# Expert phase: loading the second-layer biases together with each expert's weights

A Trainium2 kernel in raw Bass, reviewed for correctness before it was run.

## The reference

~~~python
import numpy as np
import jax
import jax.numpy as jnp
def _softmax(x, axis=-1):
    return jax.nn.softmax(x, axis=axis)
def _gelu(x):
    return jax.nn.gelu(x, approximate=True)
def _silu(x):
    return jax.nn.silu(x)
def _sigmoid(x):
    return jax.nn.sigmoid(x)
def _layernorm(x, axis=-1, eps=1e-05):
    m = jnp.mean(x, axis=axis, keepdims=True)
    v = jnp.var(x, axis=axis, keepdims=True)
    return (x - m) / jnp.sqrt(v + eps)
def _scatter_add(tgt, idx, src, axis=0):
    return tgt.at[idx].add(src)
def _segment_sum(src, seg, n):
    return jax.ops.segment_sum(src, seg, n)
kernel_name = 'mk_gps_d1_gnn_r32_6e814c'
def setup_inputs(seed: int=0):
    np.random.seed(seed)
    _w = jnp.asarray
    def _rec_inputs():
        import jax
        import jax.numpy as jnp
        _gk = jax.random.key(seed)
        x = -0.0003713 + 1 * jax.random.normal(jax.random.fold_in(_gk, 1), (3125, 256), jnp.float32)
        src = jax.random.randint(jax.random.fold_in(_gk, 2), (50000,), 0, 3125, jnp.int32)
        dst = jnp.minimum((3125 * jax.random.uniform(jax.random.fold_in(_gk, 3), (50000,)) ** 2.0).astype(jnp.int32), 99999)
        _o = jnp.argsort(dst, stable=True)
        src = src[_o]
        dst = dst[_o]
        return (x, src, dst)
    x, src, dst = _rec_inputs()
    def _L0_gnn_setup():
        import jax, jax.numpy as jnp
        import numpy as np
        N_NODES, IN_DIM, HID, OUT_DIM, H, E = (50000, 256, 256, 256, 8, 12500)
        NEG_SLOPE = 0.2
        LN_EPS = 1e-05
        key = jax.random.key(seed)
        ks = jax.random.split(key, 8)
        s = 1.0 / np.sqrt(IN_DIM)
        return {'x': jax.random.normal(ks[0], (N_NODES, IN_DIM), jnp.float32), 'edge_index': jax.random.randint(ks[1], (2, E), 0, N_NODES, jnp.int64), 'W': jax.random.normal(ks[2], (H, IN_DIM, HID), jnp.float32) * s, 'att_src': jax.random.normal(ks[3], (H, HID), jnp.float32) * s, 'att_dst': jax.random.normal(ks[4], (H, HID), jnp.float32) * s, 'bias_gat': jnp.zeros((H, HID), jnp.float32), 'gate_weights': jnp.ones((H,), jnp.float32) / H, 'ln_gamma': jnp.ones((HID,), jnp.float32), 'ln_beta': jnp.zeros((HID,), jnp.float32), 'Wo': jax.random.normal(ks[5], (OUT_DIM, HID), jnp.float32) * (1.0 / np.sqrt(HID)), 'bo': jnp.zeros((OUT_DIM,), jnp.float32)}
    _L0_gnn_all = _L0_gnn_setup()
    _L0_gnn_in = {k: v for k, v in _L0_gnn_all.items() if k in ('W', 'att_src', 'att_dst', 'bias_gat', 'gate_weights', 'ln_gamma', 'ln_beta', 'Wo', 'bo')}
    del _L0_gnn_all
    def _L0_mix_setup():
        import jax, jax.numpy as jnp
        import numpy as np
        EPS_NORM = 1e-06
        EPS_ATTN = 1e-06
        HEADS = 8
        def rmsnorm(x, w):
            ms = jnp.mean(x * x, axis=-1, keepdims=True)
            return w * (x * jax.lax.rsqrt(ms + EPS_NORM))
        def linear_attention(x, w_qkv, w_out, b_out):
            B, N, D = x.shape
            hd = D // HEADS
            qkv = (x @ w_qkv).reshape(B, N, 3, HEADS, hd)
            q, k, v = (qkv[:, :, 0], qkv[:, :, 1], qkv[:, :, 2])
            q = jax.nn.elu(q) + 1.0
            k = jax.nn.elu(k) + 1.0
            kv = jnp.einsum('bnhd,bnhm->bhdm', k, v)
            z = 1.0 / (jnp.einsum('bnhd,bhd->bnh', q, k.sum(axis=1)) + EPS_ATTN)
            out = jnp.einsum('bnhd,bhdm,bnh->bnhm', q, kv, z)
            out = out.reshape(B, N, D)
            return out @ w_out + b_out
        key = jax.random.key(seed)
        ks = jax.random.split(key, 4)
        B, N, D = (16, 256, 256)
        x = jax.random.normal(ks[0], (B, N, D), dtype=jnp.float32)
        w_norm1 = jnp.ones((D,), dtype=jnp.float32)
        w_qkv = jax.random.normal(ks[1], (D, 3 * D), dtype=jnp.float32) * 0.02
        w_out = jax.random.normal(ks[2], (D, D), dtype=jnp.float32) * 0.02
        b_out = jnp.zeros((D,), dtype=jnp.float32)
        w_norm2 = jnp.ones((D,), dtype=jnp.float32)
        return {'x': x, 'w_norm1': w_norm1, 'w_qkv': w_qkv, 'w_out': w_out, 'b_out': b_out, 'w_norm2': w_norm2}
    _L0_mix_all = _L0_mix_setup()
    _L0_mix_in = {k: v for k, v in _L0_mix_all.items() if k in ('w_norm1', 'w_qkv', 'w_out', 'b_out', 'w_norm2')}
    del _L0_mix_all
    def _L0_ffn_setup():
        import jax, jax.numpy as jnp
        import numpy as np
        B, S, H, F, E, K = (8, 128, 256, 512, 16, 2)
        EPS = 1e-05
        key = jax.random.key(seed)
        ks = jax.random.split(key, 9)
        sc = 0.02
        return {'x': jax.random.normal(ks[0], (B, S, H), dtype=jnp.float32), 'gate_w': jax.random.normal(ks[1], (H, E), dtype=jnp.float32) * sc, 'gate_b': jnp.zeros((E,), dtype=jnp.float32), 'w1': jax.random.normal(ks[2], (E, H, F), dtype=jnp.float32) * sc, 'b1': jnp.zeros((E, F), dtype=jnp.float32), 'w2': jax.random.normal(ks[3], (E, F, H), dtype=jnp.float32) * sc, 'b2': jnp.zeros((E, H), dtype=jnp.float32), 'gamma': jnp.ones((H,), dtype=jnp.float32), 'beta': jnp.zeros((H,), dtype=jnp.float32)}
    _L0_ffn_all = _L0_ffn_setup()
    _L0_ffn_in = {k: v for k, v in _L0_ffn_all.items() if k in ('gate_w', 'gate_b', 'w1', 'b1', 'w2', 'b2', 'gamma', 'beta')}
    del _L0_ffn_all
    return {'x': x, 'src': src, 'dst': dst, 'L0_gnn_W': _L0_gnn_in['W'], 'L0_gnn_att_src': _L0_gnn_in['att_src'], 'L0_gnn_att_dst': _L0_gnn_in['att_dst'], 'L0_gnn_bias_gat': _L0_gnn_in['bias_gat'], 'L0_gnn_gate_weights': _L0_gnn_in['gate_weights'], 'L0_gnn_ln_gamma': _L0_gnn_in['ln_gamma'], 'L0_gnn_ln_beta': _L0_gnn_in['ln_beta'], 'L0_gnn_Wo': _L0_gnn_in['Wo'], 'L0_gnn_bo': _L0_gnn_in['bo'], 'L0_mix_w_norm1': _L0_mix_in['w_norm1'], 'L0_mix_w_qkv': _L0_mix_in['w_qkv'], 'L0_mix_w_out': _L0_mix_in['w_out'], 'L0_mix_b_out': _L0_mix_in['b_out'], 'L0_mix_w_norm2': _L0_mix_in['w_norm2'], 'L0_ffn_gate_w': _L0_ffn_in['gate_w'], 'L0_ffn_gate_b': _L0_ffn_in['gate_b'], 'L0_ffn_w1': _L0_ffn_in['w1'], 'L0_ffn_b1': _L0_ffn_in['b1'], 'L0_ffn_w2': _L0_ffn_in['w2'], 'L0_ffn_b2': _L0_ffn_in['b2'], 'L0_ffn_gamma': _L0_ffn_in['gamma'], 'L0_ffn_beta': _L0_ffn_in['beta']}
def reference(x, src, dst, L0_gnn_W, L0_gnn_att_src, L0_gnn_att_dst, L0_gnn_bias_gat, L0_gnn_gate_weights, L0_gnn_ln_gamma, L0_gnn_ln_beta, L0_gnn_Wo, L0_gnn_bo, L0_mix_w_norm1, L0_mix_w_qkv, L0_mix_w_out, L0_mix_b_out, L0_mix_w_norm2, L0_ffn_gate_w, L0_ffn_gate_b, L0_ffn_w1, L0_ffn_b1, L0_ffn_w2, L0_ffn_b2, L0_ffn_gamma, L0_ffn_beta):
    import jax
    import jax.numpy as jnp
    def _L0_gnn_ref(x, edge_index, W, att_src, att_dst, bias_gat, gate_weights, ln_gamma, ln_beta, Wo, bo):
        import jax, jax.numpy as jnp
        import numpy as np
        N_NODES, IN_DIM, HID, OUT_DIM, H, E = (50000, 256, 256, 256, 8, 12500)
        NEG_SLOPE = 0.2
        LN_EPS = 1e-05
        N = x.shape[0]
        D = W.shape[2]
        loops = jnp.arange(N, dtype=edge_index.dtype)
        src = jnp.concatenate([edge_index[0], loops])
        dst = jnp.concatenate([edge_index[1], loops])
        h = jnp.einsum('nf,hfd->hnd', x, W)
        a_s = jnp.einsum('hnd,hd->hn', h, att_src)
        a_d = jnp.einsum('hnd,hd->hn', h, att_dst)
        e = jax.nn.leaky_relu(a_s[:, src] + a_d[:, dst], NEG_SLOPE)
        gw = jax.nn.softmax(gate_weights)
        def head_step(acc, xs):
            h_h, e_h, g_h = xs
            m = jax.ops.segment_max(e_h, dst, num_segments=N)
            ex = jnp.exp(e_h - m[dst])
            den = jax.ops.segment_sum(ex, dst, num_segments=N)
            alpha = ex / den[dst]
            out = jax.ops.segment_sum(h_h[src] * alpha[:, None], dst, num_segments=N)
            return (acc + g_h * out, None)
        agg, _ = jax.lax.scan(head_step, jnp.zeros((N, D), x.dtype), (h, e, gw))
        agg = agg + gw @ bias_gat
        res = agg + x[:, :D]
        mu = jnp.mean(res, axis=-1, keepdims=True)
        var = jnp.var(res, axis=-1, keepdims=True)
        ln = ln_gamma * (res - mu) * jax.lax.rsqrt(var + LN_EPS) + ln_beta
        return ln @ Wo.T + bo
    def _L0_mix_ref(x, w_norm1, w_qkv, w_out, b_out, w_norm2):
        import jax, jax.numpy as jnp
        import numpy as np
        EPS_NORM = 1e-06
        EPS_ATTN = 1e-06
        HEADS = 8
        def rmsnorm(x, w):
            ms = jnp.mean(x * x, axis=-1, keepdims=True)
            return w * (x * jax.lax.rsqrt(ms + EPS_NORM))
        def linear_attention(x, w_qkv, w_out, b_out):
            B, N, D = x.shape
            hd = D // HEADS
            qkv = (x @ w_qkv).reshape(B, N, 3, HEADS, hd)
            q, k, v = (qkv[:, :, 0], qkv[:, :, 1], qkv[:, :, 2])
            q = jax.nn.elu(q) + 1.0
            k = jax.nn.elu(k) + 1.0
            kv = jnp.einsum('bnhd,bnhm->bhdm', k, v)
            z = 1.0 / (jnp.einsum('bnhd,bhd->bnh', q, k.sum(axis=1)) + EPS_ATTN)
            out = jnp.einsum('bnhd,bhdm,bnh->bnhm', q, kv, z)
            out = out.reshape(B, N, D)
            return out @ w_out + b_out
        h = x + linear_attention(rmsnorm(x, w_norm1), w_qkv, w_out, b_out)
        return h + rmsnorm(h, w_norm2)
    def _L0_ffn_ref(x, gate_w, gate_b, w1, b1, w2, b2, gamma, beta):
        import jax, jax.numpy as jnp
        import numpy as np
        B, S, H, F, E, K = (8, 128, 256, 512, 16, 2)
        EPS = 1e-05
        gate_logits = x @ gate_w + gate_b
        topk_vals, topk_idx = jax.lax.top_k(gate_logits, K)
        topk_w = jax.nn.softmax(topk_vals, axis=-1)
        h = jax.nn.relu(jnp.einsum('bsh,ehf->bsef', x, w1) + b1)
        expert_out = jnp.einsum('bsef,efh->bseh', h, w2) + b2
        sel = jnp.take_along_axis(expert_out, topk_idx[:, :, :, None], axis=2)
        moe = jnp.sum(topk_w[..., None] * sel, axis=2)
        y = x + moe
        mu = jnp.mean(y, axis=-1, keepdims=True)
        var = jnp.var(y, axis=-1, keepdims=True)
        return (y - mu) / jnp.sqrt(var + EPS) * gamma + beta
    edge_index = jnp.stack([src, dst])
    xn = _layernorm(x, axis=-1)
    x = x + _L0_gnn_ref(xn, edge_index, L0_gnn_W, L0_gnn_att_src, L0_gnn_att_dst, L0_gnn_bias_gat, L0_gnn_gate_weights, L0_gnn_ln_gamma, L0_gnn_ln_beta, L0_gnn_Wo, L0_gnn_bo) + _L0_mix_ref(xn[None], L0_mix_w_norm1, L0_mix_w_qkv, L0_mix_w_out, L0_mix_b_out, L0_mix_w_norm2)[0]
    x = x + _L0_ffn_ref(_layernorm(x, axis=-1)[None], L0_ffn_gate_w, L0_ffn_gate_b, L0_ffn_w1, L0_ffn_b1, L0_ffn_w2, L0_ffn_b2, L0_ffn_gamma, L0_ffn_beta)[0]
    return x
_drawn_inputs = setup_inputs
def setup_inputs(seed=0):
    import zlib
    import numpy as np
    out = dict(_drawn_inputs(seed))
    spreads = {'L0_gnn_bias_gat': (0.0, 0.698),
     'L0_gnn_gate_weights': (0.125, 0.6),
     'L0_gnn_ln_gamma': (1.0, 0.2),
     'L0_gnn_ln_beta': (0.0, 0.1),
     'L0_gnn_bo': (0.0, 0.1),
     'L0_mix_w_norm1': (1.0, 0.6),
     'L0_mix_b_out': (0.0, 0.1),
     'L0_mix_w_norm2': (1.0, 0.2),
     'L0_ffn_gate_b': (0.0, 0.481),
     'L0_ffn_b1': (0.0, 0.8),
     'L0_ffn_b2': (0.0, 0.454),
     'L0_ffn_gamma': (1.0, 0.2),
     'L0_ffn_beta': (0.0, 0.338)}
    factors = {'L0_gnn_att_dst': 7.148,
     'L0_mix_w_qkv': 8.0,
     'L0_mix_w_out': 8.0,
     'L0_ffn_w1': 3.815,
     'L0_ffn_w2': 3.042}
    for name, (base, spread) in spreads.items():
        noise = np.random.default_rng([zlib.crc32(name.encode()), seed]).standard_normal(out[name].shape)
        drawn = base * np.exp(spread * noise) if base else spread * noise
        out[name] = jnp.asarray(drawn.astype(out[name].dtype))
    for name, factor in factors.items():
        out[name] = (out[name] * factor).astype(out[name].dtype)
    return out
~~~

## The kernel before

This version passed the check below.

Parts that the change does not touch are left out, as marked.

~~~python
from contextlib import ExitStack
import concourse.bass as bass
from concourse import mybir
P = 128
N, D, H = 3125, 256, 8
KD = D // P
NT = -(-N // P)
NP = NT * P
LAST = N - (NT - 1) * P
NE = 50000
CHUNKS = -(-NE // P)
DW = P // H
WINDOWS = -(-N // DW)
STEPS = CHUNKS + WINDOWS - 1
G, HG = 16, 8
GROUPS = -(-STEPS // G)
SJ = -(-(GROUPS * G) // P)
SP_ = SJ * P
ONE, AS = D, D + 1
RW = 272
DST_PAD = 4080
RING, FLY, LEAD, AHEAD = 55, 4, 96, 2
PARTS = 4
HP = HG // PARTS
TAB = 20
BIG = 1e30
QH = 8
HD = D // QH
E, F, FK = 16, 512, 512 // P
TILES = (2 * N + E * (P - 1)) // P
SLOTS = TILES * P
PART = NP + P
REC = 2 * E + 4
LN_EPS, RMS_EPS, ATT_EPS = 1e-5, 1e-6, 1e-6
F32 = mybir.dt.float32
I32, U32 = mybir.dt.int32, mybir.dt.uint32
ALU = mybir.AluOpType
ACT = mybir.ActivationFunctionType
AX = mybir.AxisListType
ds = bass.ds
class Count:
# ... lines 42 to 47 left out
    def then(self, tiles, n=1):
        return Count(self.sem, n, self.at(tiles - 1))
def wait(eng, count, t, k=None):
    v = count.at(t, k)
    if not isinstance(v, int) or v > 0:
        eng.wait_ge(count.sem, v)
def pipeline(eng, n, stages, U=2, extra=2, between=None):
    L = max(lag for lag, _ in stages)
# ... lines 56 to 62 left out
    if between:
        between()
    with eng.Fori(0, turns) as i:
        for u in range(U):
            for lag, stage in stages:
# ... lines 68 to 74 left out
def tile(T, t, lo, hi):
    return T[:, t, lo:hi] if isinstance(t, int) else T[:, ds(t, 1), lo:hi].rearrange("p t f -> p (t f)")
def col(T, t, n=1):
    return T[:, t * n:t * n + n] if isinstance(t, int) else T[:, ds(t * n, n)]
def row(T, t):
    return T[t * P:(t + 1) * P, :] if isinstance(t, int) else T[ds(t * P, P), :]
def at_row(ap):
    return bass.IndirectOffsetOnAxis(ap=ap, axis=0)
class Line:
    def __init__(self, sem):
        self.sem, self.n = sem, 0
    def on(self, eng):
        self.eng = eng
        return self
    def do(self, ins):
        ins.then_inc(self.sem, 1)
        self.n += 1
        self.eng.wait_ge(self.sem, self.n)
class Loads:
    def __init__(self, sem):
        self.sem, self.n = sem, 0
    def expect(self, n):
        self.n += n
    def wait(self, eng, but=0):
        eng.wait_ge(self.sem, 16 * (self.n - but))
def build(nc, a, out):
    with ExitStack() as top:
        def dram(name, shape, dt=F32):
            return nc.dram_tensor(name, shape, dt, kind="Internal").ap()
        def sb(name, shape, dt=F32, ctx=top):
            return ctx.enter_context(nc.sbuf_tensor(name, shape, dt))
        def ps(ctx, name, shape=(P, 512)):
            return ctx.enter_context(nc.psum_tensor(name, list(shape), F32))
        def sem(name):
            return top.enter_context(nc.semaphore(name))
# ... lines 110 to 164 left out
        with ExitStack() as ctx:
# ... lines 166 to 184 left out
            W = sb("W", [P, KD, H, D], ctx=ctx)
            attT = sb("attT", [P, KD, H, 2], ctx=ctx)
            WT = sb("WT", [P, KD, H, KD, P], ctx=ctx)
            wq = sb("wq", [P, KD, 3 * D + 2 * H], ctx=ctx)
            V = wq[:, :, 3 * D:3 * D + 2 * H]
# ... lines 190 to 220 left out
            with nc.Block() as block:
                @block.sync
                def _(sp):
# ... lines 224 to 240 left out
                    def store_flags(t, c, r):
                        if isinstance(t, int) and 7 <= t < 7 + SJ:
                            j = t - 7
                            sp.wait_ge(flagged, 1)
# ... lines 245 to 264 left out
                def _(act):
# ... lines 266 to 268 left out
                    act.dma_start(wn1[:, :], a["mix_w_norm1"][:, :]).then_inc(s_wq, 16)
                    act.dma_start(gw[:, :], a["gate_weights"].partition_broadcast(P)).then_inc(s_wq, 16)
                    for j in range(2 * H):
                        k, h = j // H, j % H
# ... lines 273 to 302 left out
                    def qTs(t, c, r):
                        wait(act, qT_ps, t)
                        act.activation(qT[:, :, t * P:(t + 1) * P] if isinstance(t, int) else qT[:, :, ds(t * P, P)],
                                       pq[:, 0:D].rearrange("p (k f) -> p k f", k=KD), ACT.Copy).then_inc(qT_sb.sem, 1)
                    pipeline(act, NT, [(3, qTs), (0, copies), (1, exps), (1, vs)])
                @block.tensor
                def _(pe):
# ... lines 310 to 318 left out
                    for j in range(2 * H):
                        k, h = j // H, j % H
                        if h % 2 == 0 and j >= 8:
                            pe.wait_ge(a_wq, j // 2 - 3)
                        for d in range(KD):
# ... lines 324 to 352 left out
                    def kv(t, c, r):
                        wait(pe, qk_sb, t)
                        wait(pe, v_sb, t)
                        first, last = isinstance(t, int) and t == 0, isinstance(t, int) and t == NT - 1
                        m = LAST if last else P
                        for g in range(KD):
                            mm = pe.matmul(pK[:, g, :], qk[0:m, c, D + g * P:D + (g + 1) * P], vv[0:m, c, g, :],
                                           start=first and g == 0, stop=last, skip_group_check=True)
                        mm.then_inc(kv_done.sem, 1)
                        wait(pe, qT_sb, t - 1)
# ... lines 363 to 373 left out
                def _(dve):
# ... lines 375 to 480 left out
                    FIRST = 3
                    def tables(t, c, r):
                        if isinstance(t, int) and FIRST <= t < FIRST + len(parts):
                            parts[t - FIRST]()
                    pipeline(dve, NT, [(0, norm), (2, elu), (0, tables)], extra=FIRST + len(parts) - 2)
                    dve.wait_ge(a_gw, 1)
                    line.do(dve.reciprocal(gmx[:, 1:2], gmx[:, 1:2]))
# ... lines 488 to 503 left out
        MW = HG * (H + 1)
        top_rows = dram("top_rows", (GROUPS * G, DW * MW + H + 1))
        with ExitStack() as ctx:
# ... lines 507 to 574 left out
            UPTO, CHAIN, AFTER, CARRY, TOP, LESS, SCALE, KEEP, LASTS = range(1, 10)
# ... lines 576 to 587 left out
            with nc.Block() as block:
                @block.gpsimd
                def _(pool):
                    for j in range(SJ):
                        pool.indirect_dma_start(gad[:, j, :], None, ad_rows.rearrange("(w d) h -> w (d h)", d=DW), at_row(rowc[:, 1, j:j + 1])).then_inc(s_gad, 16)
                    def landed(k):
                        pool.wait_ge(s_rows[k % len(s_rows)], 16 * (k // len(s_rows) + 1))
                        pool.sem_inc(fetched, 1)
                    for k in range(CHUNKS):
                        if k >= FLY and k % FLY == 0:
                            n = min(FLY, CHUNKS - k)
                            steps = nc.values_load_multi_w_load_instructions(free_at[0:1, k:k + n], engines=(mybir.EngineType.Pool,), min_val=1, max_val=(GROUPS + AHEAD) * G + 1)[1]
                        if k >= len(s_rows):
                            landed(k - len(s_rows))
                        if k >= FLY:
                            pool.wait_ge(prod.sem, steps[k % FLY])
                            pool.sem_inc(s_gate, 1)
                        pool.indirect_dma_start(rows[:, k % RING, :], None, node_rows[:, :], at_row(srcT[:, k:k + 1])).then_inc(s_rows[k % len(s_rows)], 16)
                    for k in range(CHUNKS - len(s_rows), CHUNKS):
                        landed(k)
                @block.vector
                def _(dve):
# ... lines 610 to 672 left out
                    def accumulate(s):
                        def stage(g):
                            k, n = 2 * g + s // HG, g * G + s
                            if s % HG == 0 and k >= VA:
                                dve.wait_ge(s_agg[k % VA], turns_of(k))
                                wait(dve, den_in, k - VA)
# ... lines 679 to 915 left out
                def _(sp):
                    sp.dma_start(bg[:, :, :], a["bias_gat"].partition_broadcast(P)).then_inc(consts.sem, 16)
                    sp.dma_start(WoT[:, :, :], a["WoT"].rearrange("(k p) n -> p k n", p=P)).then_inc(consts.sem, 16)
                    sp.dma_start(gam[:, 0, :], a["ln_gamma"][:, :]).then_inc(consts.sem, 16)
                    sp.dma_start(gam[:, 1, :], a["ln_beta"][:, :]).then_inc(consts.sem, 16)
                    sp.dma_start(bob[:, :], a["bo"].partition_broadcast(P)).then_inc(consts.sem, 16)
                    sp.dma_start(wo[:, :, :], a["mix_w_out"].rearrange("(k p) n -> p k n", p=P)).then_inc(consts.sem, 16)
                    sp.dma_start(mbo[:, :], a["mix_b_out"].partition_broadcast(1)).then_inc(consts.sem, 16)
                    @node_tile
                    def store_x2(t):
# ... lines 926 to 954 left out
                    for c in range(2):
                        sp.wait_ge(s_x2[c], 16 * len(range(c, NT, 2)))
                    wait(sp, md_sb, 3)
                    moves.expect(1)
                    sp.dma_start(md_rows.rearrange("(j p d) m -> p j (d m)", p=P, d=DW), mdT.rearrange("p j d i h -> p j (d i h)")).then_inc(moves.sem, 16)
                    for c in range(VA):
                        sp.wait_ge(s_agg[c], PARTS * 16 * len(range(c, 2 * GROUPS, VA)))
                    moves.wait(sp)
        edge_ctx.close()
        W = sb("W_again", [P, KD, H, D], ctx=node_ctx)
        x2 = sb("x2", [P, NT, D], ctx=node_ctx)
        al = sb("al", [P, 2, NT, H], ctx=node_ctx)
        with ExitStack() as ctx:
            mdw = sb("mdw", [P, 2, DW * 2 * H], ctx=ctx)
            HX = 5
# ... lines 970 to 977 left out
            T = sb("T", [P, NT, 2, E], ctx=ctx)
# ... lines 979 to 987 left out
            a_rt, m_in, free_in, zero_in = sem("a_rt"), sem("m_in"), sem("free_in"), sem("zero_in")
            cleared = sem("b2_in")
            AG = sb("AG", [P, 2, H, D], ctx=ctx)
            own = sb("own", [P, 2, H, D], ctx=ctx)
# ... lines 992 to 1012 left out
            consts.expect(4 + KD)
            s_AG, s_xo = [sem(f"s_AG{c}") for c in range(2)], [sem(f"s_xo{c}") for c in range(2)]
            lr_in, own_in, agg_in, aT_ps = Count(sem("lr_in")), Count(sem("own_in")), Count(sem("agg_in")), Count(sem("aT_ps"), 4)
            aT_a, aT_v, w_ps = Count(sem("aT_a"), 2), Count(sem("aT_v"), 2), Count(sem("w_ps"))
# ... lines 1017 to 1026 left out
            y_sum, y_mom, y_std, y_inv, y_out = y_norm = norm_counts("y")
            def clear(eng, half):
                eng.wait_ge(zero_in, 1)
                eng.wait_ge(free_in, 1)
                for e in range(half, E, 3):
                    first = eng.value_load(free_row[0:1, e:e + 1], min_val=0, max_val=E * PART - P)
                    eng.dma_start(xs_rows[ds(first, P), :], zero[:, :]).then_inc(s_scat[0] if half == 2 else cleared, 16)
            with nc.Block() as block:
                @block.sync
                def _(sp):
                    sp.dma_start(wn2[:, :], a["mix_w_norm2"].partition_broadcast(P)).then_inc(consts.sem, 16)
                    sp.wait_ge(s_mdw, 32)
                    sp.dma_start(md_win.rearrange("(j p d) m -> p j (d m)", p=P, d=DW), mdw[:, :, :]).then_inc(moves.sem, 16)
# ... lines 1040 to 1043 left out
                    for k in range(KD):
                        sp.dma_start(W[:, k, :, :], a["W"][:, k * P:(k + 1) * P, :].rearrange("h p d -> p h d")).then_inc(consts.sem, 16)
                    sp.dma_start(betb[:, :], a["ffn_beta"].partition_broadcast(P)).then_inc(consts.sem, 16)
                    sp.dma_start(gtw[:, :, :], a["ffn_gate_w"].rearrange("(k p) n -> p k n", p=P)).then_inc(consts.sem, 16)
                    sp.dma_start(gtb[:, :], a["ffn_gate_b"].partition_broadcast(P)).then_inc(consts.sem, 16)
                    sp.dma_start(jn[:, :], a["tile_no"][:, :]).then_inc(consts.sem, 16)
                    def store(t, c, r):
                        wait(sp, xo_in, t)
                        sp.dma_start(row(x2_rows, t), xo[:, c, :]).then_inc(s_xo[c], 16)
                    def load_x(t, c, r):
                        wait(sp, x_sum, t - 2)
# ... lines 1055 to 1059 left out
                    for c in range(2):
                        sp.wait_ge(s_xo[c], 16 * len(range(c, NT, 2)))
                    sp.wait_ge(cleared, 16 * (E - len(range(2, E, 3))))
                @block.gpsimd
                def _(pool):
# ... lines 1065 to 1079 left out
                    def with_x(t, c, r):
                        if isinstance(t, int) and t == 0:
                            consts.wait(pool)
                        wait(pool, hw_in, t)
# ... lines 1084 to 1092 left out
                    def with_beta(t, c, r):
                        wait(pool, y_sum, t)
                        if not isinstance(r, int) or r > 0:
                            pool.wait_ge(s_xo[c], r * 16)
                        pool.tensor_tensor(xo[:, c, :], tile(x2, t, 0, D), betb[:, :], ALU.add).then_inc(xo_in.sem, 1)
                    def scatter(t, c, r):
# ... lines 1099 to 1105 left out
                    for c in range(2):
                        pool.wait_ge(s_scat[c], 32 * len(range(c, NT, 2)) + (1 - c) * 16 * len(range(2, E, 3)))
                @block.scalar
                def _(act):
# ... lines 1110 to 1113 left out
                    def scaled(t, c, r):
                        if isinstance(t, int) and t == 0:
                            act.wait_ge(scale_in, 1)
                            act.wait_ge(s_hx[0], 16)
                        if isinstance(t, int) and t == HX:
                            act.wait_ge(s_hx[1], 16 * (NT // HX - 1))
                        wait(act, x_sum, t - 2, 3)
                        act.activation(hw[:, c, :], tile(x2, t, 0, D), ACT.Copy, scale=col(ms, t)).then_inc(hw_in.sem, 1)
                    def own_rows(t, c, r):
# ... lines 1123 to 1125 left out
                        for h in range(H):
                            ins = act.activation(own[:, c, h, :], tile(xna, t, 0, D), ACT.Copy, scale=al[:, 1, t, h:h + 1] if isinstance(t, int) else al[:, 1, ds(t, 1), h:h + 1].rearrange("p t h -> p (t h)"))
                        ins.then_inc(own_in.sem, 1)
                    def copy_a(t, c, r):
# ... lines 1130 to 1150 left out
                    def move_y(t, c, r):
                        wait(act, y_kept, t)
                        if not isinstance(r, int) or r > 0:
                            act.wait_ge(s_scat[c], r * 32)
                        act.sem_inc(s_gate, 1)
# ... lines 1156 to 1165 left out
                def _(pe):
# ... lines 1167 to 1206 left out
                    def rank(t, c, r):
                        wait(pe, picked, t)
                        wait(pe, lg_in, t + 1 if isinstance(t, int) and t == NT - 2 else t)
                        wait(pe, placed, t - 1, 2)
                        m = LAST if isinstance(t, int) and t == NT - 1 else P
                        pe.matmul(pY[:, D + E:D + 2 * E], tri[0:m, :], both[0:m, c, :], start=True, stop=True)
                        pe.matmul(pY[:, D + 2 * E:D + 3 * E], ones[0:m, :], both[0:m, c, :], start=True, stop=True).then_inc(rank_ps.sem, 1)
# ... lines 1214 to 1220 left out
                def _(dve):
                    def neighbours(lo, hi):
                        def stage(t, c, r):
# ... lines 1224 to 1226 left out
                            for h in range(lo, hi):
                                ins = dve.scalar_tensor_tensor(out=own[:, c, h, :], in0=AG[:, c, h, :], scalar=al[:, 0, t, h:h + 1] if isinstance(t, int) else al[:, 0, ds(t, 1), h:h + 1].rearrange("p t h -> p (t h)"),
                                                               in1=own[:, c, h, :], op0=ALU.mult, op1=ALU.add)
                            if hi == H:
# ... lines 1231 to 1301 left out
                    def place(i):
                        def stage(t, c, r):
# ... lines 1304 to 1315 left out
                            else:
                                if not isinstance(r, int) or r > 0:
                                    dve.wait_ge(s_scat[c], r * 32)
                                if isinstance(t, int) and t == NT - 1:
                                    ins = dve.scalar_tensor_tensor(out=slot_x[:, c, :], in0=pick[:, c, 2 * E:2 * E + 2], scalar=is_node, in1=spare_row, op0=ALU.mult, op1=ALU.add)
                                else:
# ... lines 1322 to 1341 left out
                    dve.sem_inc(al_done, 1)
                    PICK, L = [(7, top(i)) for i in range(10)], [(8, place(i)) for i in range(5)]
                    pipeline(dve, NT, [(4, residual), (5, node_out), (4, stats(0, r_norm)), (6, logits), L[0], (5, stats(1, y_norm)), L[1], PICK[0],
                                       (4, moments(0, r_norm)), L[2], (5, moments(1, y_norm)), PICK[1], (1, neighbours(0, 1)), PICK[2], (1, neighbours(1, 2)), L[3],
                                       (4, inverse(0, r_norm)), PICK[3], (5, inverse(1, y_norm)), (1, neighbours(2, 3)), (4, normalise(0, r_norm)), PICK[4],
                                       (5, normalise(1, y_norm)), L[4], (2, copy_a), PICK[5], (1, neighbours(3, 4)), PICK[6], (1, neighbours(4, 5)), PICK[7],
                                       (1, neighbours(5, 6)), PICK[8], (1, neighbours(6, 7)), PICK[9], (1, neighbours(7, H))])
                    wait(dve, placed, NT - 1)
                    line.do(dve.tensor_copy(free_row[:, :], used[0:1, :]))
                    dve.sem_inc(free_in, 1)
                    line.do(dve.tensor_tensor(te[:, 0, :], used[:, :], part_row, ALU.subtract))
                    line.do(dve.tensor_scalar(ti[:, :], te[:, 0, :], float(P - 1), None, ALU.add))
                    line.do(dve.tensor_scalar(ti[:, :], ti[:, :], 7, None, ALU.arith_shift_right))
                    line.do(dve.tensor_copy(te[:, 0, :], ti[:, :]))
                    line.do(dve.tensor_tensor_scan(te[:, 1, :], ones[:, 0:E], te[:, 0, :], 0.0, ALU.mult, ALU.add))
                    line.do(dve.tensor_tensor(te[:, 2, :], te[:, 1, :], te[:, 0, :], ALU.subtract))
                    line.do(dve.tensor_scalar(te[:, 2, :], te[:, 2, :], float(P), None, ALU.mult))
                    line.do(dve.tensor_tensor(te[:, 2, :], te[:, 2, :], part_row, ALU.subtract))
                    line.do(dve.tensor_tensor(tj[:, 0, :, :], te[0:1, 1, :].unsqueeze(1).to_broadcast([1, TILES, E]), jn[:, :].unsqueeze(2).to_broadcast([1, TILES, E]), ALU.is_le))
                    line.do(dve.tensor_tensor(tj[:, 1, :, :], tj[:, 0, :, :], te[0:1, 0, :].unsqueeze(1).to_broadcast([1, TILES, E]), ALU.mult))
                    line.do(dve.tensor_reduce(tv[:, 0:2, :], tj[:, :, :, :], AX.X, ALU.add))
                    line.do(dve.tensor_scalar(expert_of[:, :], tv[:, 0, :], float(E - 1), None, ALU.min))
                    line.do(dve.tensor_tensor(tv[:, 1, :], jn[:, :], tv[:, 1, :], ALU.subtract))
                    line.do(dve.tensor_scalar(tv[:, 2, :], tv[:, 0, :], float(E), float(P), ALU.is_lt, ALU.mult))
                    line.do(dve.tensor_tensor(tv[:, 1, :], tv[:, 1, :], tv[:, 2, :], ALU.mult))
                    line.do(dve.tensor_scalar(tv[:, 3, :], tv[:, 0, :], float(E - 1), float(PART), ALU.min, ALU.mult))
                    line.do(dve.tensor_tensor(row_of[:, :], tv[:, 1, :], tv[:, 3, :], ALU.add))
                    wait(dve, pick_kept, NT - 1)
                    line.do(dve.tensor_tensor(T[:, :, :, :], picks[:, :, 0:2 * E].rearrange("p t (k e) -> p t k e", k=2),
                                              te[:, 2, :].unsqueeze(1).unsqueeze(1).to_broadcast([P, NT, 2, E]), ALU.mult))
                    line.do(dve.tensor_reduce(sy[:, :, :], T[:, :, :, :], AX.X, ALU.add))
                    line.do(dve.tensor_tensor(sy[:, :, :], sy[:, :, :], picks[:, :, 2 * E:2 * E + 2], ALU.add))
                    line.do(dve.tensor_scalar(slot[:, :, :].rearrange("p k t -> p t k"), sy[:, :, :], float(SLOTS - 1), None, ALU.min))
                    dve.tensor_tensor(m[:, 0, :], picks[:, :, 2 * E + 3], picks[:, :, 2 * E + 2], ALU.subtract).then_inc(m_in, 1)
                    dve.wait_ge(a_rt, 1)
                    line.do(dve.tensor_scalar(m[:, 1, :], m[:, 0, :], 1.0, None, ALU.add))
                    line.do(dve.reciprocal(wts[:, 0, :], m[:, 1, :]))
                    line.do(dve.tensor_tensor(wts[:, 1, :], wts[:, 0, :], m[:, 0, :], ALU.mult))
        node_ctx.close()
        experts_ctx = ExitStack()
        w1 = sb("w1", [P, E, KD, F], ctx=experts_ctx)
        w2 = sb("w2", [P, E, FK, D], ctx=experts_ctx)
        b1 = sb("b1", [P, E, FK], ctx=experts_ctx)
        b2 = sb("b2", [P, E, D], ctx=experts_ctx)
        WS = 2
        s_w = [sem(f"s_w{i}") for i in range(WS)]
        def load_weights(eng, e):
            eng.dma_start(w1[:, e, :, :], a["ffn_w1"][e, :, :].rearrange("(k p) f -> p k f", p=P)).then_inc(s_w[e % WS], 16)
            eng.dma_start(w2[:, e, :, :], a["ffn_w2"][e, :, :].rearrange("(k p) f -> p k f", p=P)).then_inc(s_w[e % WS], 16)
        with ExitStack() as ctx:
            U = 6
            S3 = 3
            xe = sb("xe", [P, S3, D], ctx=ctx)
            xeT = sb("xeT", [P, 2, KD, P], ctx=ctx)
            w1e = sb("w1e", [P, S3, KD, F], ctx=ctx)
            hT = sb("hT", [P, 2, FK, P], ctx=ctx)
            ye = sb("ye", [P, 2, D], ctx=ctx)
            pX = [ps(ctx, f"pXe{c}") for c in range(2)]
            pH = [ps(ctx, f"pHe{c}") for c in range(2)]
            pY = [ps(ctx, f"pYe{c}") for c in range(2)]
            s_xe = [sem(f"s_xe{c}") for c in range(S3)]
            s_ye = [sem(f"s_ye{c}") for c in range(2)]
            w_ready = sem("w_ready")
            xeT_ps, xeT_sb = xT_ps.again(NT), xT_sb.again(NT)
            w1_in, he_ps = Count(sem("w1_in")), Count(sem("he_ps"))
            he_sb, ye_ps, ye_sb = (Count(sem(n)) for n in ("he_sb", "ye_ps", "ye_sb"))
            def nth(c, r, slots):
                return r * (U // slots) + c // slots
            def expert(eng, j):
                return eng.value_load(expert_of[0:1, j:j + 1] if isinstance(j, int) else expert_of[0:1, ds(j, 1)], min_val=0, max_val=E - 1)
            def of_expert(T, e, k):
                return T[:, ds(e, 1), k, :].rearrange("p e n -> p (e n)")
            VU = 4
            flat_w1 = w1e[:, :, :, :].rearrange("p c k f -> p (c k f)")
            g = flat_w1[:, 0:VU * 2 * D].rearrange("p (u k f) -> p u k f", k=2, f=D)
            xb = sb("xb", [P, 2, D], ctx=ctx)
            v = flat_w1[:, VU * 2 * D:VU * 3 * D].rearrange("p (u f) -> p u f", f=D)
            o = sb("o", [P, 2, D], ctx=ctx)
            sf = sb("sf", [P, VU, 8], ctx=ctx)
            gb = sb("gb", [P, D], ctx=ctx)
            s_g = [sem(f"s_g{c}") for c in range(VU)]
            consts.expect(2)
            b2_in = s_xo[0]
            b2_from = 16 * len(range(0, NT, 2))
            s_xb, s_out = [sem(f"s_xb{c}") for c in range(2)], [sem(f"s_out{c}") for c in range(2)]
            v_in, v_mom, v_sd, v_inv = Count(sem("v_in"), 2), y_mom.again(NT), y_std.again(NT), y_inv.again(NT)
            o_in = Count(sem("o_fin"), 2)
            def turn_of(c, r):
                return r * (VU // 2) + c // 2
            with nc.Block() as block:
                @block.sync
                def _(sp):
                    load_weights(sp, 0)
                    sp.dma_start(b1[:, :, :], a["ffn_b1"][:, :, :]).then_inc(consts.sem, 16)
                    sp.wait_ge(s_w[0], 32)
                    sp.sem_inc(w_ready, 1)
                    for c in range(S3):
                        sp.wait_ge(s_xe[c], 16)
                    sp.dma_start(b2[:, :, :], a["ffn_b2"].partition_broadcast(P)).then_inc(b2_in, 16)
                    consts.wait(sp, 1)
                    for e in range(1, E):
                        load_weights(sp, e)
                        if e > 1:
                            sp.wait_ge(s_w[(e - 1) % WS], 32 * ((e - 1) // WS + 1))
                            sp.sem_inc(w_ready, 1)
                    sp.wait_ge(s_w[(E - 1) % WS], 32 * ((E - 1) // WS + 1))
                    sp.sem_inc(w_ready, 1)
                    sp.dma_start(gb[:, :], a["ffn_gamma"].partition_broadcast(P)).then_inc(consts.sem, 16)
                    def load(t, c, r):
                        wait(sp, o_in, t - 2)
                        sp.dma_start(xb[:, c % 2, :], row(x2_rows, t)).then_inc(s_xb[c % 2], 16)
                    def store(t, c, r):
                        wait(sp, o_in, t)
                        sp.dma_start(row(out, t), o[:, c % 2, :]).then_inc(s_out[c % 2], 16)
                    pipeline(sp, NT, [(2, store), (0, load)], VU, VU)
                    for c in range(2):
                        sp.wait_ge(s_out[c], 16 * len(range(c, NT, 2)))
                @block.scalar
                def _(act):
                    def load(j, c, r):
                        wait(act, xeT_ps, j - S3)
                        first = act.value_load(row_of[0:1, j:j + 1] if isinstance(j, int) else row_of[0:1, ds(j, 1)], min_val=0, max_val=E * PART - P)
                        act.dma_start(xe[:, c % S3, :], xs_rows[ds(first, P), :]).then_inc(s_xe[c % S3], 16)
                    def relu(j, c, r):
                        if isinstance(j, int) and j == 0:
                            consts.wait(act, 1)
                        e = expert(act, j)
                        wait(act, he_ps, j)
                        wait(act, ye_ps, j - 2)
                        act.sem_inc(s_gate, 1)
                        for f in range(FK):
                            ins = act.activation(hT[:, c % 2, f, :], pH[c % 2][:, f * P:(f + 1) * P], ACT.Relu,
                                                 bias=b1[:, ds(e, 1), f:f + 1].rearrange("p e f -> p (e f)"))
                        ins.then_inc(he_sb.sem, 1)
                    pipeline(act, TILES, [(0, load), (2, relu)], U, S3)
                    def std(t, c, r):
                        wait(act, v_mom, t)
                        act.activation(sf[:, c, 7:8], sf[:, c, 7:8], ACT.Sqrt, bias=eps[:, 0:1]).then_inc(v_sd.sem, 1)
                    pipeline(act, NT, [(0, std)], VU, VU)
                @block.tensor
                def _(pe):
                    def turn(j, c, r):
                        pe.wait_ge(s_xe[c % S3], (nth(c, r, S3) + 1) * 16)
                        wait(pe, xeT_sb, j - 2)
                        for k in range(KD):
                            mm = pe.transpose(pX[c % 2][:, k * P:(k + 1) * P], xe[:, c % S3, k * P:(k + 1) * P], ident)
                        mm.then_inc(xeT_ps.sem, 1)
                    def hidden(j, c, r):
                        wait(pe, w1_in, j)
                        wait(pe, xeT_sb, j)
                        wait(pe, he_sb, j - 2)
                        for f in range(FK):
                            for k in range(KD):
                                mm = pe.matmul(pH[c % 2][:, f * P:(f + 1) * P], w1e[:, c % S3, k, f * P:(f + 1) * P], xeT[:, c % 2, k, :], start=(k == 0), stop=(k == KD - 1))
                        mm.then_inc(he_ps.sem, 1)
                    def output(j, c, r):
                        e = expert(pe, j)
                        wait(pe, he_sb, j)
                        wait(pe, ye_sb, j - 2)
                        pe.sem_inc(s_gate, 1)
                        for f in range(FK):
                            mm = pe.matmul(pY[c % 2][:, 0:D], hT[:, c % 2, f, :], of_expert(w2, e, f), start=(f == 0), stop=(f == FK - 1))
                        mm.then_inc(ye_ps.sem, 1)
                    pipeline(pe, TILES, [(1, hidden), (0, turn), (2, output)], U, S3)
                @block.vector
                def _(dve):
                    def copy_x(j, c, r):
                        wait(dve, xeT_ps, j)
                        wait(dve, he_ps, j - 2)
                        dve.tensor_copy(xeT[:, c % 2, :, :], pX[c % 2][:, 0:D].rearrange("p (k f) -> p k f", k=KD)).then_inc(xeT_sb.sem, 1)
                    def take_w1(j, c, r):
                        e = expert(dve, j)
                        dve.wait_ge(w_ready, e + 1)
                        wait(dve, he_ps, j - S3)
                        dve.sem_inc(s_gate, 1)
                        dve.tensor_copy(w1e[:, c % S3, :, :], w1[:, ds(e, 1), :, :].rearrange("p e k f -> p (e k) f")).then_inc(w1_in.sem, 1)
                    def add_b2(j, c, r):
                        if isinstance(j, int) and j == 0:
                            dve.wait_ge(b2_in, b2_from + 16)
                        e = expert(dve, j)
                        wait(dve, ye_ps, j)
                        if not isinstance(j, int) or j >= 2:
                            dve.wait_ge(s_ye[c % 2], nth(c, r, 2) * 16)
                        dve.sem_inc(s_gate, 1)
                        dve.tensor_tensor(ye[:, c % 2, :], pY[c % 2][:, 0:D], b2[:, ds(e, 1), :].rearrange("p e n -> p (e n)"), ALU.add).then_inc(ye_sb.sem, 1)
                    pipeline(dve, TILES, [(1, copy_x), (0, take_w1), (3, add_b2)], U, S3)
                    consts.wait(dve)
                    def add_expert(k):
                        def stage(t, c, r):
                            if k == 0:
                                dve.wait_ge(s_g[c], (r + 1) * 32)
                            else:
                                wait(dve, v_in, t, 1)
                            w = wts[:, k, t:t + 1] if isinstance(t, int) else wts[:, k, ds(t, 1)]
                            dve.scalar_tensor_tensor(out=v[:, c, :], in0=g[:, c, k, :], scalar=w, in1=v[:, c, :] if k else tile(y_all, t, 0, D), op0=ALU.mult, op1=ALU.add).then_inc(v_in.sem, 1)
                        return stage
                    def stats(t, c, r):
                        wait(dve, v_in, t)
                        dve.sem_inc(s_gate, 1)
                        dve.bn_stats(sf[:, c, 0:6], v[:, c, :]).then_inc(v_mom.sem, 1)
                    def moments(t, c, r):
                        wait(dve, v_mom, t, 1)
                        dve.sem_inc(s_gate, 1)
                        dve.bn_aggr(sf[:, c, 6:8], sf[:, c, 0:6]).then_inc(v_mom.sem, 1)
                    def inverse(t, c, r):
                        wait(dve, v_sd, t)
                        dve.reciprocal(sf[:, c, 7:8], sf[:, c, 7:8]).then_inc(v_inv.sem, 1)
                    def scaled(t, c, r):
                        if not isinstance(t, int) or t >= 2:
                            dve.wait_ge(s_out[c % 2], turn_of(c, r) * 16)
                        wait(dve, v_mom, t)
                        dve.scalar_tensor_tensor(out=o[:, c % 2, :], in0=v[:, c, :], scalar=sf[:, c, 6:7], in1=gb[:, :], op0=ALU.subtract, op1=ALU.mult).then_inc(o_in.sem, 1)
                    def finish(t, c, r):
                        wait(dve, o_in, t, 1)
                        wait(dve, v_inv, t)
                        dve.wait_ge(s_xb[c % 2], (turn_of(c, r) + 1) * 16)
                        dve.scalar_tensor_tensor(out=o[:, c % 2, :], in0=o[:, c % 2, :], scalar=sf[:, c, 7:8], in1=xb[:, c % 2, :], op0=ALU.mult, op1=ALU.add).then_inc(o_in.sem, 1)
                    pipeline(dve, NT, [(0, add_expert(0)), (1, inverse), (1, scaled), (0, add_expert(1)), (1, finish), (0, stats), (0, moments)], VU, VU)
                @block.gpsimd
                def _(pool):
                    def store(j, c, r):
                        wait(pool, ye_sb, j)
                        pool.sem_inc(s_gate, 1)
                        pool.dma_start(row(ys_rows, j), ye[:, c % 2, :]).then_inc(s_ye[c % 2], 16)
                    pipeline(pool, TILES, [(0, store)], U, S3)
                    for c in range(2):
                        pool.wait_ge(s_ye[c], 16 * (TILES // 2))
                    for t in range(NT):
# ... lines 1570 to 1573 left out
def constants():
# ... lines 1575 to 1580 left out
    parts = [np.eye(P), p[:, None] < p[None, :], np.ones((P, P)), same_window, np.tile(np.arange(16), (P, 1)),
             p[:, None] + P * np.arange(SJ)[None, :], window_in_tile, (p % DW)[:, None], same_step,
             np.tile(E - np.arange(E), (P, 1)), np.tile(PART * np.arange(E), (P, 1)),
# ... lines 1584 to 1607 left out
def kernel(**inputs):
# ... lines 1609 to 1612 left out
    args = {k: nc.dram_tensor("in_" + k, v.shape, mybir.dt.from_np(v.dtype), kind="ExternalInput").ap()
            for k, v in arrays.items()}
    out = nc.dram_tensor("out", (NP, D), F32, kind="ExternalOutput").ap()
# ... lines 1616 to 1619 left out
~~~

## The change

The expert phase used to fetch all sixteen `b2` bias rows in one broadcast transfer with its own semaphore threshold, issued after the first token tiles had arrived. This version moves each expert's bias row into `load_weights`, next to that expert's `w1` and `w2`, so the three arrive as one unit of 48 on `s_w`. The separate bias wait on the vector engine and the sync engine's wait for the first token tiles both go away. `w_ready` now announces weights and bias together.

~~~diff
--- before.py
+++ after.py
@@ -1387,8 +1387,9 @@
         s_w = [sem(f"s_w{i}") for i in range(WS)]
         def load_weights(eng, e):
             eng.dma_start(w1[:, e, :, :], a["ffn_w1"][e, :, :].rearrange("(k p) f -> p k f", p=P)).then_inc(s_w[e % WS], 16)
             eng.dma_start(w2[:, e, :, :], a["ffn_w2"][e, :, :].rearrange("(k p) f -> p k f", p=P)).then_inc(s_w[e % WS], 16)
+            eng.dma_start(b2[:, e, :], a["ffn_b2"][e, :].partition_broadcast(P)).then_inc(s_w[e % WS], 16)
         with ExitStack() as ctx:
             U = 6
             S3 = 3
             xe = sb("xe", [P, S3, D], ctx=ctx)
@@ -1420,10 +1421,8 @@
             sf = sb("sf", [P, VU, 8], ctx=ctx)
             gb = sb("gb", [P, D], ctx=ctx)
             s_g = [sem(f"s_g{c}") for c in range(VU)]
             consts.expect(2)
-            b2_in = s_xo[0]
-            b2_from = 16 * len(range(0, NT, 2))
             s_xb, s_out = [sem(f"s_xb{c}") for c in range(2)], [sem(f"s_out{c}") for c in range(2)]
             v_in, v_mom, v_sd, v_inv = Count(sem("v_in"), 2), y_mom.again(NT), y_std.again(NT), y_inv.again(NT)
             o_in = Count(sem("o_fin"), 2)
             def turn_of(c, r):
@@ -1432,20 +1431,17 @@
                 @block.sync
                 def _(sp):
                     load_weights(sp, 0)
                     sp.dma_start(b1[:, :, :], a["ffn_b1"][:, :, :]).then_inc(consts.sem, 16)
-                    sp.wait_ge(s_w[0], 32)
+                    sp.wait_ge(s_w[0], 48)
                     sp.sem_inc(w_ready, 1)
-                    for c in range(S3):
-                        sp.wait_ge(s_xe[c], 16)
-                    sp.dma_start(b2[:, :, :], a["ffn_b2"].partition_broadcast(P)).then_inc(b2_in, 16)
                     consts.wait(sp, 1)
                     for e in range(1, E):
                         load_weights(sp, e)
                         if e > 1:
-                            sp.wait_ge(s_w[(e - 1) % WS], 32 * ((e - 1) // WS + 1))
+                            sp.wait_ge(s_w[(e - 1) % WS], 48 * ((e - 1) // WS + 1))
                             sp.sem_inc(w_ready, 1)
-                    sp.wait_ge(s_w[(E - 1) % WS], 32 * ((E - 1) // WS + 1))
+                    sp.wait_ge(s_w[(E - 1) % WS], 48 * ((E - 1) // WS + 1))
                     sp.sem_inc(w_ready, 1)
                     sp.dma_start(gb[:, :], a["ffn_gamma"].partition_broadcast(P)).then_inc(consts.sem, 16)
                     def load(t, c, r):
                         wait(sp, o_in, t - 2)
@@ -1515,10 +1511,8 @@
                         wait(dve, he_ps, j - S3)
                         dve.sem_inc(s_gate, 1)
                         dve.tensor_copy(w1e[:, c % S3, :, :], w1[:, ds(e, 1), :, :].rearrange("p e k f -> p (e k) f")).then_inc(w1_in.sem, 1)
                     def add_b2(j, c, r):
-                        if isinstance(j, int) and j == 0:
-                            dve.wait_ge(b2_in, b2_from + 16)
                         e = expert(dve, j)
                         wait(dve, ye_ps, j)
                         if not isinstance(j, int) or j >= 2:
                             dve.wait_ge(s_ye[c % 2], nth(c, r, 2) * 16)
~~~

## The check

The check is the build for the chip, then a run in the instruction-level simulator with its race detector on. The run must end, and the outputs must be finite and agree with the reference within bounds. The ways it can end:

A. it passes
B. a data race: two accesses to the same memory (SBUF, PSUM or DRAM) that nothing orders, a PSUM bank conflict among them
C. a semaphore race: a wait that different increments can meet, or an increment or clear that is not ordered with a wait and can change what the wait sees
D. deadlock or hang: instructions wait on each other for ever, whether the build finds the cycle, the simulator stops, or the run times out
E. NaN or inf turns up in an output or on the way
F. wrong values: finite, but they differ from the reference by more than the check allows
G. a read of memory that was never written or still holds another tile's data, or an access out of bounds
H. the build refuses the kernel: no space, an operand or instruction that the hardware rules do not allow, or a check of the builder such as low-precision accumulation
I. the chip stops the program with an error

## The review, before the run

**Counts on `s_w`.** Each `load_weights` call now raises `s_w[e % 2]` three times by 16, which is 48.
- Expert 0 is waited at 48 before `w_ready` becomes 1.
- At e=2 the wait is `s_w[1]` >= 48, for expert 1. At e=3 it is `s_w[0]` >= 96, for experts 0 and 2. At e=4 it is `s_w[1]` >= 96, for experts 1 and 3.
- The final wait is 48 * (15 // 2 + 1) = 384, and the eight odd experts give 8 * 48 = 384.
- No 32 is left behind, and `w_ready` ends at 1 + 14 + 1 = 16.

**Can another expert's increments meet a wait early?** Expert e+2 uses the semaphore of expert e. The program issues `load_weights(sp, e + 2)` only after the trip that waited for expert e. Expert 2 is issued after `sp.wait_ge(s_w[0], 48)`, and expert 3 after the e=2 trip waited for expert 1. Only one group of three is in flight per semaphore. Each wait asks for the full count, so the partial-count hazard in the Trainium skill's "DMA: Bandwidth & Descriptors" does not arise.

**Who orders the read of `b2`.** This is the place that deserves the least trust, because `add_b2` lost its own wait.
- The reader is `dve.tensor_tensor(... b2[:, ds(e, 1), :] ...)` at lag 3.
- The same engine ran `take_w1` for the same j at lag 0, with `dve.wait_ge(w_ready, e + 1)` on the same `expert_of` entry.
- `w_ready` reaches e+1 only after `sp` has seen all 48 increments for expert e, the bias row among them. The order DMA, `s_w`, `sp`, `w_ready`, DVE is complete before `add_b2(j)`.
- PE's read of `w2` already relied on a longer chain from that same wait, and it passed.

**Writes beside reads.** While DVE reads `b2[:, e, :]`, `sp` may be filling later rows. Each row is a separate 1 KiB per partition, so the bytes are disjoint. `w1` and `w2` already use this pattern with a register-held slice.

**Reused SBUF.** `b2` lies on memory freed by the previous inner context, and row 0 is now written at the start of the block.
- `load_weights(sp, 0)` already wrote `w1` and `w2` onto freed memory at that point, so the end of the previous block must order it.
- That block also drains its transfers: `s_xo`, `cleared` and `s_scat` are waited to their totals.
- The removed `s_xe` waits ordered only the bias transfer behind three token loads. Nothing else needs them.

**Deadlock.** `sp` has fewer waits. It depends only on its own DMAs before the output pipeline, so no new cycle forms.

**`consts`.** `consts.expect(2)` still covers `b1` and `gb`. `consts.wait(sp, 1)` still means that `b1` has landed.

**Leftover names.** `b2_in` and `b2_from` vanish together with every visible use. `s_xo[0]` stays at its earlier total.

**Shape and legality.** The old transfer filled [P, E, D] from `a["ffn_b2"].partition_broadcast(P)`, so the source is [E, D]. `a["ffn_b2"][e, :]` is then a row of 256, broadcast the way the one-dimensional `ffn_gamma` is. The destination `b2[:, e, :]` is [128, 256], with a contiguous last dimension and fp32 on both sides. There is no cast, so issue from SP is allowed. No allocation changed.

**Uninitialised reads.** All sixteen rows are loaded. `expert_of` is capped at E-1, and the tail tiles wait for `w_ready` = 16.

**Numerics.** The same bias values enter the same fp32 addition.

Chances: A 92, B 3, C 1, D 1, E 0.5, F 0.5, G 0.5, H 1, I 0.5.

Forecast: A

## The result

The version passed the check. It also gave the right result on a Trainium2 chip.

## Which parts matter

Each of these was run through the same check:

- the change without its part at lines 1391 to 1391 (from `with ExitStack() as ctx:`) of the kernel before: deadlocked ("DeadlockException: Deadlock detected! / simulate(): machine quiescent with 5 timeline(s) still parked — deadlock: /   core 0 I-32034: parked on SemWait { wait: SyncWait { sync_type: semaphore, id: 232, ant_name: Some("s_w0"), wait_mode: sem_ge_imm, wait_value: Some(48), wait_reg: None }, receive_overhead_ns: 0 }")
- the change without its part at lines 1445 to 1447 (from `sp.wait_ge(s_w[(e - 1) % WS], 32 * ((e - 1) // WS + 1))`) of the kernel before: failed with a semaphore race ("SemaphoreRace: SP (I-32044) waits for semaphore $233 s_w1 >= 32, which can be met by SP (I-32037) (incremented it to 16), SP (I-32038) (incremented it to 32) and also by SP (I-32038) (incremented it to 32), SP (I-32039) (incremented it to 48): on hardware the wait may pass after either.")

## Why

The change moves the bias rows from a private semaphore threshold into the group that `s_w` counts. It holds because all three places that count the group moved from 32 to 48 together, and because `add_b2` still sits behind a wait that now covers the bias.

**The count for expert 0.** `load_weights(sp, 0)` issues three transfers on `s_w[0]`, 3 * 16 = 48, and `sp.wait_ge(s_w[0], 48)` asks for exactly that. The run without the added `b2` transfer shows the slip on one side. Only 32 can arrive, and the tool reports a park on `s_w0` with `wait_value: Some(48)`. In code order the two remaining transfers come first, then this wait, then `sp.sem_inc(w_ready, 1)`. So `sp` waits for increments that nothing issues, and DVE's `dve.wait_ge(w_ready, e + 1)` can never be met. The message counts five parked timelines but the printed part names only this one.

**The counts for later experts.** At trip e=2 the wait is 48 * (1 // 2 + 1) = 48 on `s_w[1]`, against expert 1's three transfers. At e=3 it is 96 on `s_w[0]`, for experts 0 and 2. The last is 384 against eight odd experts at 48.

The run with those waits left at 32 shows the slip on the other side. The tool names `s_w1 >= 32` and increments to 16, 32 and 48. The first three increments of `s_w1` are expert 1's, so two of its three transfers could meet the wait while the third is still in flight. Asking for the full total removes that choice.

**No increment from the next group.** Each semaphore serves every second expert. `load_weights(sp, e)` comes before the wait for expert e-1 in the same trip, so two experts are in flight at once, but on different semaphores. Expert 2 goes onto `s_w[0]` after expert 0's wait, and expert 3 onto `s_w[1]` after the e=2 trip waited for expert 1. With `WS = 1` a wait could be met by mixed groups; that was not run.

**The read of `b2`.** `add_b2` lost `dve.wait_ge(b2_in, b2_from + 16)`. What orders it now is `take_w1` on the same engine, at lag 0 against lag 3, for the same j and the same entry of `expert_of`. That stage waits for `w_ready` at e+1, which `sp` reaches only after expert e's full group. Rows still being filled for later experts are other bytes, as the slices of `w1` and `w2` already were.

**Reused memory.** Row 0 of `b2` is now written at the start of the block, on memory an earlier phase freed. Expert 0's slices of `w1` and `w2` were written onto freed memory equally early in the version that passed before, and the race detector reported nothing for the new write.

**The removed `s_xe` waits.** They stood before the bias transfer and before the loop over experts 1 to 15, so they delayed both. The pass shows that neither the orderings nor the values the check watches needed them.

**Not settled.** No run isolates the removal of the `b2_in` wait or of the `s_xe` waits. That the chain through `take_w1` alone orders the read is argued from the code and agrees with the clean pass. Whether the change is faster is not shown.

## On a chip

The Trainium skill's "DMA: Bandwidth & Descriptors" says a count below the full total does not tell which bytes have landed. Here every `s_w` wait asks for the full total of what has been issued on it, and the run on a Trainium2 chip gave the right result. One such run does not sample every timing.

## The review in hindsight

The forecast of A was right. The deciding step was the count on `s_w`, "which is 48", carried through expert 0, the middle trips and the final 384, together with the chain "DMA, `s_w`, `sp`, `w_ready`, DVE". The two runs with a part left out bear on exactly those counts: too few increments leaves `sp` parked, too low a wait is a semaphore race.

One sentence was too narrow. The review says "The removed `s_xe` waits ordered only the bias transfer behind three token loads." They also stood ahead of the loop `for e in range(1, E):` in the same engine's program, so they held back the weights of experts 1 to 15 and the `gb` load as well. Reading the old `sp` block from top to bottom shows it. The claim that nothing else needs them agrees with the pass, but the freed-memory argument should have covered those earlier writes to `w1` and `w2` too.

## What to carry to other kernels

When a transfer joins a group that is in flight together on one semaphore, change every wait that counts the group, the one in the loop and those before and after it, to the new full total. Here a wait raised without the transfer deadlocked, and the transfer added without raising the later waits was a semaphore race, since different subsets of the group could meet the wait. When a reader loses its own wait, find the earlier wait on the same engine, for the same index, whose signal now covers the moved data.
